# A change to a kernel

A Trainium2 kernel in raw Bass. Each change is traced through the code before it is run; then its result is given, and at the end why.

## The inputs

The reference program's inputs, by name, type and shape:

~~~text
x: float32 [2, 512, 128]
ctx_1024: float32 [2, 77, 128]
mask_1x1xSxS2_ik0: int32 [1, 1, 512, 77]
mask_1x1xSxS2_fk1: float32 [1, 1, 512, 77]
mask_BxS2_bk0: bool [2, 77]
L0_ffn_w_gate: float32 [384, 128]
L0_ffn_w_up: float32 [384, 128]
L0_ffn_w_down: float32 [128, 384]
L1_xattn_Wq: float32 [128, 128]
L1_xattn_bq: float32 [128]
L1_xattn_Wk: float32 [128, 128]
L1_xattn_bk: float32 [128]
L1_xattn_Wv: float32 [128, 128]
L1_xattn_bv: float32 [128]
L1_xattn_Wo: float32 [128, 128]
L1_xattn_bo: float32 [128]
L1_ffn_ln1_weight: float32 [128]
L1_ffn_ln1_bias: float32 [128]
L1_ffn_ln2_weight: float32 [128]
L1_ffn_ln2_bias: float32 [128]
L1_ffn_qkv_weight: float32 [256, 128]
L1_ffn_proj_weight: float32 [128, 128]
L1_ffn_router_weight: float32 [128, 8]
L1_ffn_moe_w1: float32 [8, 128, 512]
L1_ffn_moe_w2: float32 [8, 512, 128]
L2_xattn_Wq: float32 [128, 128]
L2_xattn_bq: float32 [128]
L2_xattn_Wk: float32 [128, 128]
L2_xattn_bk: float32 [128]
L2_xattn_Wv: float32 [128, 128]
L2_xattn_bv: float32 [128]
L2_xattn_Wo: float32 [128, 128]
L2_xattn_bo: float32 [128]
L2_ffn_Wqkv: float32 [6, 128, 3072]
L2_ffn_q_scale: float32 [6, 64]
L2_ffn_k_scale: float32 [6, 64]
L2_ffn_Wo: float32 [6, 1024, 128]
L2_ffn_ln_g: float32 [6, 128]
L2_ffn_ln_b: float32 [6, 128]
L2_ffn_W1: float32 [6, 128, 682]
L2_ffn_b1: float32 [6, 682]
L2_ffn_W2: float32 [6, 341, 128]
L2_ffn_b2: float32 [6, 128]
L3_xattn_g1: float32 [128]
L3_xattn_b1: float32 [128]
L3_xattn_g2: float32 [128]
L3_xattn_b2: float32 [128]
L3_xattn_Wq: float32 [128, 1024]
L3_xattn_Wkv: float32 [128, 2048]
L3_xattn_Wout: float32 [1024, 128]
L3_ffn_gamma: float32 [128]
L3_ffn_beta: float32 [128]
L3_ffn_router_w: float32 [8, 128]
L3_ffn_W1: float32 [8, 128, 512]
L3_ffn_W2: float32 [8, 512, 128]
~~~

## The kernel

This version passes the check below. Parts that the changes do not touch are left out, as marked.

~~~python
from contextlib import ExitStack
import numpy as np
import concourse.bass as bass
from concourse import mybir
F32 = mybir.dt.float32
F16 = mybir.dt.float16
BF16 = mybir.dt.bfloat16
I32 = mybir.dt.int32
U8 = mybir.dt.uint8
ALU = mybir.AluOpType
ACT = mybir.ActivationFunctionType
X = mybir.AxisListType.X
PARTS = 8
P = 128
B = 2
S = 512
T = B * S
NT = T // P
KC = 77
H = 16
# ... lines 21 to 23 left out
SEG = 8
SC = S // SEG
STEPS = KC + SEG - 1
ROWS = SEG + KC + SEG
DH = P // H
HK = H * KC
HKC = -(-HK // P)
HKP = HKC * P
# ... lines 32 to 38 left out
WIN = 32
INNER = H * D2
FFI = 341
GUESS = float(0x5f3759df - 2 ** 30 - 2 ** 22)
QW = 384
QMAX = 32767.0
MAGIC = 1.5 * 2.0 ** 23
class Tally:
    def __init__(self):
        self.seen = {}
# ... lines 49 to 52 left out
def build(nc, io):
    ctx = ExitStack()
    n = Tally()
    def sem(name):
        return ctx.enter_context(nc.semaphore(name))
    def sb(name, shape, dt=F32, at=None):
        return (at or ctx).enter_context(nc.sbuf_tensor(name, shape, dt))
# ... lines 60 to 63 left out
    PS = ctx.enter_context(nc.psum_tensor("PS", [P, 8, 512], F32))
    x = sb("x", [P, B, S])
    xn = sb("xn", [P, B, S])
# ... lines 67 to 75 left out
    def const(name):
        a, w = C_AT[name]
        return cst[:, a:a + w]
# ... lines 79 to 81 left out
    ident = const("ident")
    loaded = sem("loaded")
    x_ready = sem("x_ready")
    vec_step = sem("vec_step")
    LOADS = 2
# ... lines 87 to 89 left out
    class Chain:
        def __init__(self, s, who="dve"):
            self.s, self.who = s, who
        def step(self, ins):
            ins.then_inc(self.s, 1)
            self.at = n(self.who, self.s)
        def link(self, eng, ins):
            ins.then_inc(self.s, 1)
            eng.wait_ge(self.s, n(self.who, self.s))
    order = Chain(vec_step)
    class Norm:
        def __init__(self, tag, parts=(0, 1), banks=(6, 7), chain=None):
            self.parts, self.banks, self.chain = parts, banks, chain or order
            self.mean_ready = sem(tag + "_mean_ready")
            self.centred = sem(tag + "_centred")
            self.squared = sem(tag + "_squared")
            self.var_ready = sem(tag + "_var_ready")
            self.std_ready = sem(tag + "_std_ready")
            self.rstd_ready = sem(tag + "_rstd_ready")
            self.spread_ready = sem(tag + "_spread_ready")
            self.normed = sem(tag + "_normed")
            self.uses = {}
        def wait(self, eng, who, halves=2):
# ... lines 113 to 135 left out
        def act(self, act):
# ... lines 137 to 142 left out
            act.activation(rstd[:, 0, :], PS[:, self.banks[self.parts[0]], 0:B * self.BLOCKS], ACT.Sqrt,
                           bias=const("eps")).then_inc(self.std_ready, 1)
        def dve(self, dve, src, dst, gamma=None, beta=None):
# ... lines 146 to 164 left out
    class Align:
        OUT = ((0, 56, 0, 49), (56, STEPS, 49, KC))
        PATH = ((64, KC), (40, 64), (0, 40))
        def __init__(self):
# ... lines 169 to 182 left out
            early = ExitStack()
            self.c0 = sb("al_c0", [P, B * KC], at=early)
            self.c1 = sb("al_c1", [P, B * KC], at=early)
# ... lines 186 to 197 stand in the diff
            self.xsq = sem("al_xsq")
            self.prod_ready = sem("al_prod_ready")
            self.d2_ready = sem("al_d2_ready")
# ... lines 201 to 219 left out
        def skew_load(self, eng, b):
            for i in range(SEG):
                j = SEG - 1 - i
                eng.dma_start(self.skew[SEG * b + i:SEG * b + i + 1, j:j + KC, :],
                              self.dist[:, b, SC * j:SC * j + SC]).then_inc(self.skew_in, 16)
# ... lines 225 to 227 left out
        def pool(self, pool):
            pool.memset(self.big[:, :, :], BIG).then_inc(self.big_set, 1)
            pool.memset(self.cur[:, :, 0:1], BIG).then_inc(self.big_set, 1)
        def sp(self, sp):
            sp.wait_ge(self.big_set, 3)
            sp.wait_ge(self.dist_ready, 1)
            self.skew_load(sp, 0)
            attend1.vb_sp(sp)
            for c, (k0, k1, r0, r1) in enumerate(self.OUT):
                sp.wait_ge(self.scan_done, k1 + 1)
                for b in range(B):
                    sp.dma_start(self.strip(b, k0, k1), self.hist[SEG * b:SEG * b + SEG, k0 + 1:k1 + 1, 1:])\
                      .then_inc(self.costs_out, 16)
                sp.wait_ge(self.costs_out, 32 * c + 32)
                for b in range(B):
                    sp.dma_start(self.cur[r0:r1, b, 1:], self.costs[b, SEG + r0:SEG + r1, :]).then_inc(self.rows_in, 16)
                    a, z = max(r0, 1), r1
                    sp.dma_start(self.big[a:z, b, 1:], self.costs[b, SEG + a - 1:SEG + z - 1, :])\
                      .then_inc(self.rows_in, 16)
            sp.wait_ge(self.enter_ready, 1)
            self.path_load(sp, 0)
        def act(self, act):
            act.wait_ge(context_loaded, 16 * CONTEXT_LOADS)
            for b in range(B):
# ... lines 252 to 254 left out
            for b in range(B):
                act.activation(sq[:, b, :], xn[:, b, :], ACT.Square).then_inc(self.xsq, 1)
            for b in range(B):
                act.wait_ge(self.d2_ready, b + 1)
                act.activation(self.dist[:, b, :], self.t0[:, b, :], ACT.Sqrt).then_inc(self.dist_ready, 1)
            act.wait_ge(self.big_set, 3)
# ... lines 261 to 266 stand in the diff
            for b in range(B):
                if b == 0:
                    pe.wait_ge(self.ctxm2_ready, 1)
                pe.wait_ge(self.xsq, b + 1)
                pe.matmul(PS[0:KC, b, :], const("one")[:, 0:KC], sq[:, b, :], start=True, stop=False)
                pe.matmul(PS[0:KC, b, :], self.ctxm2[:, KC * b:KC * b + KC], xn[:, b, :],
# ... lines 273 to 278 stand in the diff
                pe.wait_ge(self.on_ready, b + 1)
                pe.matmul(PS[:, b, :], ctxN[:, b, :], self.t1[:, b, :], start=True, stop=True)\
                  .then_inc(self.sum_ready, 1)
        def ctx_pe(self, pe):
            pe.matmul(PS[:, 6, 0:B * KC], const("mean"), ctxT[:, :], start=True, stop=True).then_inc(norm.mean_ready, 1)
            pe.wait_ge(norm.squared, n("pe", norm.squared))
            pe.matmul(PS[:, 6, 256:256 + B * KC], const("mean"), self.c1[:, :], start=True, stop=True)\
# ... lines 286 to 294 left out
        def ctx_out_dve(self, dve):
# ... lines 296 to 301 left out
            for r in (0, D2):
                one = slice(r, r + 1)
# ... lines 304 to 306 left out
            dve.tensor_copy(oneb[:, :], const("one")).then_inc(self.cn_ready, 1)
# ... lines 308 to 312 left out
        def dve(self, dve):
            iota = const("iota")
# ... lines 315 to 317 left out
            for b in range(B):
                dve.wait_ge(self.prod_ready, b + 1)
                dve.tensor_scalar(self.t0[:, b, :], PS[0:KC, b, :], self.aa[:, b:b + 1], 0.0, ALU.add, ALU.max)\
                   .then_inc(self.d2_ready, 1)
            a = C_AT["rinit"][0]
            dve.tensor_copy(self.hist[:, 0, :], cst[0:32, a:a + SC + 1]).then_inc(self.scan_done, 1)
# ... lines 324 to 329 stand in the diff
                now, last = self.hist[:, k + 1, :], self.hist[:, k, :]
                dve.wait_ge(self.scan_done, k + 1)
                dve.stream_shuffle(now[:, 0:1], last[:, SC:SC + 1], shift)
                dve.tensor_tensor(self.low[:, :], last[:, 1:], last[:, 0:SC], ALU.min).then_inc(self.shifted, 1)
# ... lines 334 to 339 stand in the diff
            above, diag, left = self.big[:, :, 1:], self.big[:, :, 0:S], self.cur[:, :, 0:S]
            cols = iota[0:KC, :].unsqueeze(1).broadcast_to([KC, B, S])
            order.step(dve.tensor_tensor(self.t1[:, :, :], diag, above, ALU.is_le))
# ... lines 343 to 350 left out
            for b in range(B):
                order.step(dve.tensor_tensor_scan(self.left[:, b, :], self.t0[:, b, :], self.t0[:, b, :], 0.0,
                                                  ALU.max, ALU.max))
            dve.memset(self.ent[:, KC - 1:KC], float(S - 1)).then_inc(self.walked, 1)
            landed = {r1 - 1: k for k, (r0, r1) in enumerate(self.PATH)}
            for k in range(KC - 1):
                at = KC - 1 - k
# ... lines 358 to 364 stand in the diff
            dve.sem_inc(self.ent_ready, 1)
            dve.wait_ge(self.entT_ready, 1)
            order.link(dve, dve.tensor_copy(self.entT[:, :], PS[0:KC, 2, 0:B]))
            dve.wait_ge(order.s, order.at)
            for b in range(B):
                order.step(dve.scalar_tensor_tensor(
                    self.keep[:, b, :], iota[0:KC, :], self.entT[:, b:b + 1], self.left[:, b, :],
                    ALU.is_equal, ALU.mult, accum_out=self.exT[:, b:b + 1]))
                order.link(dve, dve.tensor_scalar(self.t0[:, b, :], iota[0:KC, :], self.entT[:, b:b + 1], None,
                                                  ALU.is_le))
                dve.scalar_tensor_tensor(self.t1[:, b, :], iota[0:KC, :], self.exT[:, b:b + 1], self.t0[:, b, :],
                                         ALU.is_ge, ALU.mult).then_inc(self.on_ready, 1)
            for b in range(B):
                dve.wait_ge(self.sum_ready, b + 1)
                dve.tensor_tensor(x[:, b, :], x[:, b, :], PS[:, b, :], ALU.add).then_inc(x_ready, 1)
# ... lines 380 to 428 stand in the diff
            for k in range(3):
                for c in range(self.CH):
                    mm = pe.transpose(PS[:, 3 + k, P * c:P * c + P], self.wraw[:, k, P * c:P * c + P], ident)
                mm.then_inc(self.wT_ready, 1)
        def weights_act(self, act):
            for k in range(3):
# ... lines 435 to 507 stand in the diff
                    for b in range(B):
                        act.wait_ge(self.prod, k + 1)
                        act.activation(self.h[:, dst, c, S * b:S * b + S], PS[:, k % 6, :], ACT.Copy)\
# ... lines 511 to 517 stand in the diff
                      turned=3 * NT, pT_ready=3 * NT, mixed=NT, o_ready=2, out_prod=2)
        sems = {}
        def __init__(self, tag, mask_is_int, use, early):
            self.tag, self.mask_is_int = tag, mask_is_int
            self.past = {k: use * v for k, v in self.COUNTS.items()}
            name = lambda a: tag + "_" + a
            self.wkv = sb(name("wkv"), [P, 2, P], at=early)
            self.mraw = sb(name("mraw"), [P, NT // B, KC], I32 if mask_is_int else F32, at=early)
            self.k = sb(name("k"), [P, B, KC], at=early)
            self.v = sb(name("v"), [KC, B, P], at=early)
            if not use:
                self.sems.update({k: sem("ca_" + k) for k in self.COUNTS})
            (self.w_in, self.qo_in, self.mask_ready, self.pads, self.kv_prod, self.kv_ready, self.kb_ready, self.vb_out,
             self.vb_in, self.q_prod, self.q_ready, self.scores, self.scores_read, self.centred, self.exps,
             self.rden_ready, self.probs, self.turned, self.pT_ready, self.mixed, self.o_ready, self.out_prod) = [
                self.sems[what] for what in self.COUNTS]
        def late(self):
            at = self.stack = ExitStack()
            name = lambda a: self.tag + "_" + a
            self.wqo = sb(name("wqo"), [P, 2, P], at=at)
            self.q = sb(name("q"), [P, B, S], at=at)
            self.s = sb(name("s"), [P, 3, HKP], at=at)
            self.pT = sb(name("pT"), [P, 2, HKC, P], at=at)
            self.o = sb(name("o"), [P, B, S], at=at)
            self.mx = sb(name("mx"), [P, 2, H], at=at)
            self.den = sb(name("den"), [P, 2, H], at=at)
            self.rden = sb(name("rden"), [P, 2, H], at=at)
# ... lines 545 to 553 left out
        def sp(self, sp):
            w = io[self.tag + "_w"]
            sp.dma_start(self.wqo[:, :, :], w[:, 0::3, :]).then_inc(self.qo_in, 16)
        def vb_sp(self, sp):
            sp.wait_ge(self.kv_ready, self.past["kv_ready"] + 2)
            for b in range(B):
                blocks = view(ca_blocks, b * HKP * P, [[P, KC], [KC * P + DH, H], [1, DH]])
                sp.dma_start(blocks, self.v[:, b, :].rearrange("k (h d) -> k h d", h=H)).then_inc(self.vb_out, 16)
# ... lines 562 to 573 left out
        def kv_dve(self, dve, bank):
# ... lines 575 to 577 left out
            dve.tensor_scalar(self.k[:, :, :].rearrange("p b k -> p (b k)"), PS[:, bank, 0:B * KC],
                              column(self.tag + "_bk"), None, ALU.add).then_inc(self.kv_ready, 1)
        def kv_act(self, act, bank):
# ... lines 581 to 583 left out
            act.activation(self.k[:, :, :].rearrange("p b k -> p (b k)"), PS[:, bank, 0:B * KC], ACT.Identity,
                           bias=column(self.tag + "_bk")).then_inc(self.kv_ready, 1)
# ... lines 586 to 677 left out
        def dve(self, dve):
            scale = float(1.0 / np.sqrt(np.float32(DH)))
            dve.wait_ge(self.mask_ready, self.past["mask_ready"] + 1)
            dve.wait_ge(self.pads, self.past["pads"] + 1)
            for t in range(NT + 1):
                if t < NT:
# ... lines 684 to 688 left out
                    for g, (h0, nh) in enumerate(HGROUPS):
                        ins = dve.scalar_tensor_tensor(
# ... lines 691 to 706 left out
            for b in range(B):
                dve.wait_ge(self.out_prod, self.past["out_prod"] + b + 1)
                dve.scalar_tensor_tensor(x[:, b, :], PS[:, 7 - 7 * b, :], column(self.tag + "_bo"), x[:, b, :],
                                         ALU.add, ALU.add).then_inc(x_ready, 1)
    class PairAttention:
        def __init__(self):
            at = self.stack = ExitStack()
            self.w = sb("pa_w", [P, 4, P], at=at)
            self.h0 = sb("pa_h0", [P, B, S], at=at)
            self.h2 = sb("pa_h2", [P, B, S], at=at)
            self.q = sb("pa_q", [P, S], at=at)
            self.v = sb("pa_v", [P, B, S], at=at)
            self.qk = sb("pa_qk", [P, B, S], at=at)
            self.s = sb("pa_s", [P, B, S], at=at)
            self.m = sb("pa_m", [P, S], at=at)
            (self.w_in, self.prod, self.q_ready, self.v_ready, self.qk_ready, self.scores, self.s1_ready,
             self.centred, self.exps, self.mixed, self.out_prod, self.h2_ready) = [
                sem("pa_" + what) for what in (
                "w_in prod q_ready v_ready qk_ready scores s1_ready centred exps mixed out_prod h2_ready").split()]
        def sp(self, sp):
            sp.dma_start(self.w[:, :, :], io["pa_w"]).then_inc(self.w_in, 16)
        def pe(self, pe):
# ... lines 729 to 732 left out
            for bank, (w, b) in enumerate(((0, 1), (1, 0), (1, 1), (2, 0), (2, 1))):
                if bank == 3:
                    pe.wait_ge(attend2.kv_ready, 4)
                pe.matmul(PS[:, bank, :], self.w[:, w, :], xn[:, b, :], start=True, stop=True).then_inc(self.prod, 1)
# ... lines 737 to 758 left out
        def dve(self, dve):
# ... lines 760 to 777 left out
            dve.tensor_tensor(self.qk[:, 0, :], self.s[:, 0, :], self.s[:, 1, :], ALU.add).then_inc(self.mixed, 1)
            for b in range(B):
                dve.wait_ge(self.out_prod, b + 1)
                dve.tensor_tensor(self.h2[:, b, :], self.h0[:, b, :], PS[:, b, :], ALU.add).then_inc(self.h2_ready, 1)
            dve.wait_ge(self.h2_ready, 2)
            norm.dve(dve, self.h2, xn, column("pa_ln2w"), column("pa_ln2b"))
    class Experts:
# ... lines 785 to 788 left out
        def __init__(self, tag, act_fn, temperature, capped, use):
            self.tag, self.fn, self.temperature, self.capped = tag, act_fn, temperature, capped
            self.past = {k: use * v for k, v in self.COUNTS.items()}
            at = self.stack = ExitStack()
            name = lambda a: tag + "_" + a
            self.router = sb(name("router"), [P, E], at=at)
            self.w1 = sb(name("w1"), [P, 2, FF], at=at)
            self.w2 = sb(name("w2"), [P, 2, FF // P, P], at=at)
            self.g = sb(name("g"), [P, 4, NT, E], at=at)
            self.r = sb(name("r"), [P, 2, NT], at=at)
            self.wT = sb(name("wT"), [E, T], at=at)
            self.rank = sb(name("rank"), [E, T], at=at)
            self.ones = sb(name("ones"), [E, T], at=at)
            self.wb = sb(name("wb"), [P, E, B, S], at=at)
            self.h = sb(name("h"), [P, 2, FF // P, S], at=at)
            self.y = sb(name("y"), [P, 2, S], at=at)
            if not use:
                self.sems.update({k: sem("ex_" + k) for k in self.COUNTS})
            (self.router_in, self.rank_step, self.logits, self.g_centred, self.g_exps, self.g_ready, self.g_turned,
             self.wT_ready, self.wb_prod, self.wb_ready, self.w_in0, self.w_in1, self.h_prod, self.h_ready,
             self.y_prod, self.y_used, self.y_step) = [self.sems[what] for what in self.COUNTS]
            self.w_in = (self.w_in0, self.w_in1)
# ... lines 811 to 814 left out
        def sp(self, sp, between=None):
            sp.dma_start(self.router[:, :], io[self.tag + "_router"]).then_inc(self.router_in, 16)
            for e in range(2):
                self.load(sp, e, e)
            if between is not None:
                between(sp)
            with sp.Fori(0, E // 2 - 1) as i:
                for slot in range(2):
                    sp.wait_ge(self.y_prod, self.past["y_prod"] + i * 4 + 2 * slot + 4)
                    e = i * 2 + 2 + slot
                    sp.dma_start(self.w1[:, slot, :], io[self.tag + "_w1"][bass.ds(e, 1)].rearrange("a p f -> p (a f)"))\
                      .then_inc(self.w_in[slot], 16)
                    sp.dma_start(self.w2[:, slot, :, :],
                                 io[self.tag + "_w2"][bass.ds(e, 1)].rearrange("a (c p) d -> p (a c) d", p=P))\
                      .then_inc(self.w_in[slot], 16)
        def pool(self, pool):
            pool.memset(self.ones[:, :], 1.0).then_inc(self.rank_step, 1)
        def gate_dve(self, dve):
# ... lines 833 to 837 left out
            def pick(src, dst):
# ... lines 839 to 855 left out
            if not self.capped:
                for b in range(B):
                    dve.wait_ge(self.g_turned, self.past["g_turned"] + b + 1)
                    dve.tensor_copy(self.wT[:, S * b:S * b + S], PS[0:E, 6 + b, :]).then_inc(self.wT_ready, 1)
                return
            dve.wait_ge(self.rank_step, self.past["rank_step"] + 1)
            for b in range(B):
                dve.wait_ge(self.g_turned, self.past["g_turned"] + 1 + b)
                init = self.rank[:, S - 1:S] if b else 0.0
                dve.tensor_tensor_scan(self.rank[:, S * b:S * b + S], self.ones[:, S * b:S * b + S],
                                       PS[0:E, 6 + b, :], init, ALU.mult, ALU.add).then_inc(self.rank_step, 1)
                dve.wait_ge(self.rank_step, self.past["rank_step"] + 2 + b)
            for b in range(B):
                dve.wait_ge(self.g_turned, self.past["g_turned"] + 3 + b)
                dve.scalar_tensor_tensor(self.wT[:, S * b:S * b + S], self.rank[:, S * b:S * b + S], float(CAP),
                                         PS[0:E, 6 + b, :], ALU.is_le, ALU.mult).then_inc(self.wT_ready, 1)
# ... lines 872 to 887 left out
        def spread_pe(self, pe, u):
            e, b = divmod(u, B)
            if u < 2:
                pe.wait_ge(self.wT_ready, self.past["wT_ready"] + 2)
# ... lines 892 to 939 left out
        def act(self, act):
# ... lines 941 to 943 left out
            act.activation(g, g, ACT.Exp, scale=1.0 / self.temperature).then_inc(self.g_exps, 1)
# ... lines 945 to 952 left out
        def dve(self, dve, base):
# ... lines 954 to 957 left out
            with dve.Fori(0, E // 2) as i:
                for u in range(4):
# ... lines 960 to 966 left out
                    dve.tensor_tensor(x[:, b, :], x[:, b, :], self.y[:, u % 2, :], ALU.add).then_inc(self.y_step, 1)
            dve.wait_ge(self.y_step, self.past["y_step"] + 2 * E)
            dve.sem_inc(x_ready, 2)
    class Stack:
# ... lines 971 to 973 left out
        def __init__(self):
# ... lines 975 to 1038 left out
        def load_w(self, sp, l, k):
            src = io["st_wqkv"][l:l + 1, :, INNER * k:INNER * k + INNER].rearrange("a p n -> p (a n)")
            sp.dma_start(self.wqkv[:, l % 2, k, :], src).then_inc(self.w_in, 16)
        def load_f(self, sp, l):
            one = lambda name: io[name][l:l + 1]
# ... lines 1044 to 1053 left out
        def v_load(self, sp, T, e, h, first, count, to, signal):
            rows = slice(64 * e + WIN * h, 64 * e + WIN * h + WIN)
            src = view(self.v_out, ((T % 4) * P + WIN * first) * INNER + 512 * e,
# ... lines 1057 to 1161 left out
        def dve_tables(self, dve, l):
# ... lines 1163 to 1165 left out
            for k in range(2):
                for j in range(2):
                    ins = dve.tensor_tensor(self.rot[:, k, j, :, :], self.base[:, k, j, :, :],
# ... lines 1169 to 1202 left out
        def act_turn_r(self, act, T, g):
            t = T % self.TILES
            act.wait_ge(self.r_turned, 4 * T + g + 1)
            src = PS[:, 4 + g % 2, :].rearrange("p (c n) -> p c n", c=4)
# ... lines 1207 to 1331 left out
        def act_ln_square(self, act, u):
# ... lines 1333 to 1337 left out
            act.activation(xc[:, 0, :], PS[:, 6, :], ACT.Copy, scale=self.sv[:, l % 2, 0:1]).then_inc(self.scaled, 1)
# ... lines 1339 to 1347 left out
        def act_ln_root(self, act, u):
            act.wait_ge(self.var, u + 1)
            act.activation(self.rs[:, 0, :], PS[:, 7, 0:self.TILES], ACT.Sqrt, bias=const("eps")).then_inc(self.std, 1)
# ... lines 1351 to 1353 left out
        def pe_spread(self, pe, u):
# ... lines 1355 to 1357 left out
            mm.then_inc(self.spread, 1)
        def dve_ln_out(self, dve, u):
# ... lines 1360 to 1362 left out
            dve.wait_ge(self.spread, u + 1)
# ... lines 1364 to 1366 left out
            dve.tensor_scalar(self.xfn[:, :], xc[:, 0, :], self.sv[:, l % 2, 1:2], None, ALU.add).then_inc(self.ffn_in, 1)
        def pe_up(self, pe, u, j):
# ... lines 1369 to 1374 left out
            pe.matmul(PS[0:w, 6, :], self.w1[:, l % 2, FFI + a:FFI + a + w], self.xfn[:, :], start=True, stop=True)\
              .then_inc(self.up, 1)
            pe.matmul(PS[0:w, 7, :], self.w1[:, l % 2, a:a + w], self.xfn[:, :], start=True, stop=True)\
              .then_inc(self.up, 1)
        def act_gelu(self, act, u, j):
            l, (a, w) = u // B, self.CHUNKS[j]
            act.wait_ge(self.up, 6 * u + 2 * j + 1)
            if j == 2:
                act.wait_ge(self.act_ready, 3 * u + 1)
            act.activation(self.gel[0:w, j % 2, :], PS[0:w, 6, :], ACT.Gelu,
                           bias=self.sv[0:w, l % 2, 6 + j:7 + j]).then_inc(self.gelu, 1)
        def dve_gate(self, dve, u, j):
            l, (a, w) = u // B, self.CHUNKS[j]
            dve.wait_ge(self.gelu, 3 * u + j + 1)
            dve.wait_ge(self.up, 6 * u + 2 * j + 2)
            dve.scalar_tensor_tensor(self.hid[0:w, j, :], PS[0:w, 7, :], self.sv[0:w, l % 2, 3 + j:4 + j],
                                     self.gel[0:w, j % 2, :], ALU.add, ALU.mult).then_inc(self.act_ready, 1)
# ... lines 1392 to 1505 left out
        def dve(self, dve):
# ... lines 1507 to 1545 left out
            for b in range(B):
                dve.wait_ge(self.down_added, B * DEPTH)
                dve.tensor_tensor(x[:, b, :], x[:, b, :], xn[:, b, :], ALU.add).then_inc(x_ready, 1)
# ... lines 1549 to 1555 left out
    class LatentAttention:
        KEYS = S + KC
        TK = S // P + 1
        PAIRS = INNER // P
# ... lines 1560 to 1564 left out
        def __init__(self):
            at = self.stack = ExitStack()
            s = lambda name, shape, dt=F32: sb("la_" + name, shape, dt, at=at)
            self.h0 = s("h0", [P, B, S])
            self.wo = s("wo", [P, self.PAIRS, P])
            self.wc = s("wc", [P, self.PAIRS, 3, P])
            self.q = s("q", [P, 2, B, S])
            self.k = s("k", [P, 2, B, self.KEYS])
            self.v = s("v", [P, 2, B, self.TK, P])
            self.p = s("p", [P, 2, 2, self.KEYS])
            self.pT = s("pT", [P, 2, 2, self.TK, 2 * P])
            self.nmx = s("nmx", [P, 4, 2])
            self.den = s("den", [P, 4, 2])
            self.rden = s("rden", [P, 4, 2])
            self.sums = s("sums", [P, 2, 2 * P])
            self.oT = s("oT", [P, self.PAIRS, B, S])
            self.w_in, self.proj, self.act_took, self.dve_took = pair.w_in, pair.prod, pair.q_ready, pair.v_ready
            self.scores, self.maxed, self.exps, self.mixed = pair.scores, pair.centred, pair.exps, pair.mixed
            self.out_prod, self.turned, self.pT_main = pair.out_prod, pair.qk_ready, pair.s1_ready
            self.rdens, self.sums_ready, self.oT_ready = quantised.prod, quantised.evac, quantised.mx_ready
            self.wc_in, self.pT_other = [sem("la_" + what) for what in ("wc_in", "pT_other")]
        def c(self, what, k):
            return self.WAS.get(what, 0) + k
        def sp(self, sp):
            sp.dma_start(self.wc[:, 0, :, :], io["la_wc"][0]).then_inc(self.wc_in, 16)
            sp.dma_start(self.wc[:, 1:, :, :], io["la_wc"][1:].rearrange("i p k n -> p i k n")).then_inc(self.w_in, 16)
            sp.dma_start(self.wo[:, :, :], io["la_wo"]).then_inc(self.w_in, 16)
# ... lines 1592 to 1633 left out
        def act_piece(self, act, i, k):
            act.wait_ge(self.proj, self.c("proj", self.PIECES * i + k + 1))
            dst, src, scale = self.piece(i, k)
            act.activation(dst, src, ACT.Copy, scale=scale).then_inc(self.act_took, 1)
        def dve_piece(self, dve, i, k):
            dve.wait_ge(self.proj, self.c("proj", self.PIECES * i + k + 1))
            dst, src, _ = self.piece(i, k)
            dve.tensor_copy(dst, src).then_inc(self.dve_took, 1)
        def pe_scores(self, pe, v):
# ... lines 1643 to 1660 left out
            for e in (1, 0):
                one = slice(D2 * e, D2 * e + 1)
# ... lines 1663 to 1712 left out
        def pe(self, pe):
# ... lines 1714 to 1739 left out
            early, late = tuple(range(self.PAIRS - 1)), (self.PAIRS - 1,)
# ... lines 1741 to 1776 left out
        def dve(self, dve):
# ... lines 1778 to 1792 left out
            for b in range(B):
                dve.wait_ge(self.out_prod, self.c("out_prod", b + 1))
                dve.tensor_tensor(x[:, b, :], x[:, b, :], PS[:, 2 * b, :], ALU.add).then_inc(x_ready, 1)
# ... lines 1796 to 1812 left out
    ca_blocks = dram("ca_blocks", [B, HKP, P])
    keep = ExitStack()
# ... lines 1815 to 1825 stand in the diff
    attend2 = ContextAttention("l2", False, 1, pair.stack)
    experts1 = Experts("m1", ACT.Gelu, 1.0, True, 0)
    experts1.stack.close()
    pair.stack.close()
    attend2.late()
    attend2.stack.close()
    keep.close()
    stack = Stack()
# ... lines 1834 to 1842 left out
    def _(sp):
        sp.dma_start(x[:, :, :], io["xT"]).then_inc(loaded, 16)
        sp.dma_start(cst[:, 0:C_FIRST], io["cst"][:, 0:C_FIRST]).then_inc(loaded, 16)
        sp.dma_start(ctxT[:, :], io["ctxT"]).then_inc(context_loaded, 16)
# ... lines 1847 to 1858 stand in the diff
        pair.sp(sp)
        attend2.early_sp(sp)
        experts1.sp(sp, attend2.vb_sp)
        sp.wait_ge(x_ready, 8)
        attend2.sp(sp)
        sp.wait_ge(x_ready, 10)
        stack.sp(sp)
        sp.wait_ge(x_ready, 12)
        latents.sp(sp)
        sp.wait_ge(x_ready, 14)
        experts3.sp(sp)
        sp.wait_ge(x_ready, 2 * PARTS)
        sp.dma_start(out, x[:, :, :]).then_inc(loaded, 16)
        sp.wait_ge(loaded, 16 * LOADS + 16)
    @block.gpsimd
    def _(pool):
        align.pool(pool)
        pool.wait_ge(x_ready, 4)
        attend1.pool(pool)
        pool.wait_ge(x_ready, 6)
# ... lines 1879 to 1881 left out
        pool.wait_ge(x_ready, 8)
        attend2.pool(pool)
        pool.wait_ge(x_ready, 10)
        stack.pool(pool)
    @block.scalar
    def _(act):
        act.wait_ge(loaded, 16 * LOADS)
# ... lines 1889 to 1895 stand in the diff
        norm.act(act)
        attend2.kv_act(act, 3)
# ... lines 1898 to 1910 left out
    def _(pe):
        pe.wait_ge(loaded, 16 * LOADS)
# ... lines 1913 to 1919 stand in the diff
        norm.pe(pe, x, x_ready)
        attend2.pe_prepare(pe, 3)
        pair.pe(pe)
        experts1.pe(pe)
        norm.pe(pe, x, x_ready)
        attend2.pe(pe)
        norm.pe(pe, x, x_ready)
# ... lines 1927 to 1936 left out
    def _(dve):
        align.strips_dve(dve)
        dve.wait_ge(loaded, 16 * LOADS)
# ... lines 1940 to 1946 stand in the diff
        norm.dve(dve, x, pair.h0)
        pair.dve(dve)
        experts1.dve(dve, pair.h2)
        norm.dve(dve, x, xn)
        attend2.dve(dve)
        norm.dve(dve, x, stack.y0)
        stack.dve(dve)
# ... lines 1954 to 1959 left out
        norm.dve(dve, h7, xn, column("m3_g"), column("m3_b"))
        experts3.dve(dve, h7)
    ctx.close()
def spans(parts):
    at, out = 0, {}
    for name, width in parts:
# ... lines 1966 to 1972 stand in the diff
           "pa_ln1w": "L1_ffn_ln1_weight", "pa_ln1b": "L1_ffn_ln1_bias",
           "pa_ln2w": "L1_ffn_ln2_weight", "pa_ln2b": "L1_ffn_ln2_bias",
# ... lines 1975 to 1977 left out
V_AT, V_ALL = spans([(k, 1) for k in VECTORS])
R_AT, R_ALL = spans([("l1_bv", P), ("l2_bv", P)])
def constants():
    c = np.zeros((P, C_ALL), np.float32)
    def put(name, a):
        at, w = C_AT[name]
        c[:, at:at + w] = a
    put("ident", np.eye(P))
    put("mean", 1.0 / P)
    put("one", 1.0)
# ... lines 1988 to 1993 stand in the diff
    put("iota", np.arange(S)[None])
    put("centre", np.eye(P) - 1.0 / P)
    head = np.arange(P) // DH
    put("blk8", head[:, None] == head[None])
    put("hm", head[:, None] == np.arange(H)[None])
    put("kidx", (E - np.arange(E))[None])
# ... lines 2000 to 2002 left out
    scale = ((half + 0.4 * D2) / (1.4 * D2)).astype(np.float32)[None] ** ((token - S // 2) / (WIN // 2))[:, None]
# ... lines 2004 to 2010 left out
    first = seen & ~((np.arange(P)[:, None] < WIN) & (jj < WIN))
# ... lines 2012 to 2054 left out
def kernel(**inputs):
# ... lines 2056 to 2059 left out
    io = {k: nc.dram_tensor("in_" + k, a.shape, mybir.dt.from_np(a.dtype), kind="ExternalInput").ap()
          for k, a in arrays.items()}
    io["out"] = nc.dram_tensor("out_x", (P, B, S), F32, kind="ExternalOutput").ap()
# ... lines 2063 to 2066 left out
~~~

## The check

Each version is built for the chip and then run in the instruction-level simulator with its race detector on. The run must end, and the outputs must be finite and agree with the reference within bounds. A version can fail by a data race, a semaphore race, a deadlock, NaN or inf, wrong values, a read of memory that it has not written, or a refusal by the build. The simulator fills memory that was never written with NaN and refuses most reads of bytes that still belong to an earlier tile. The race detector takes semaphore waits and drains, with what follows from them, as order. Queue order serves between TensorE's matmuls and transposes, except in the row-tile case below; on another engine it does not order a compute instruction's write after an earlier compute instruction's read, whatever the distance. It also counts as data races, when nothing orders them, two engines on one PSUM bank and 32-partition quadrant, reads included; two matmuls from different row tiles of one tiling mode into one bank and quadrant; and two Pool instructions in which different Q7 cores both read or both write the same 16 partitions, the cores being counted from each operand's start partition. A wait on an engine's compute instruction covers its earlier compute instructions. Most reads of SBUF or PSUM bytes last written under another tensor's name are refused, padding included.

## Change 1, to the kernel above

~~~diff
--- before.py
+++ after.py
@@ -186,12 +186,12 @@
             self.c2 = sb("al_c2", [P, B * KC], at=early)
             self.mraw = sb("al_mraw", [D2 + 1, B * KC], U8, at=early)
             self.mneg = sb("al_mneg", [D2 + 1, B * KC], at=early)
+            quantised.early(early)
             early.close()
             self.path = sb("al_path", [B, KC, S], F16, at=at)
             self.ent = sb("al_ent", [B, KC], at=at)
             self.entT = sb("al_entT", [KC, B], at=at)
             self.exT = sb("al_exT", [KC, B], at=at)
-            self.pick = sb("al_pick", [B, 2, S], at=at)
             self.costs = dram("al_costs", [B, ROWS, S])
             self.big_set = sem("al_big_set")
             self.aa_ready = sem("al_aa_ready")
@@ -261,6 +261,7 @@
             act.wait_ge(self.dist_ready, 2)
             self.skew_load(act, 1)
             self.ctx_act(act)
+            quantised.weights_act(act)
             act.wait_ge(self.enter_ready, 2)
             self.path_load(act, 1)
         def pe(self, pe):
@@ -273,6 +274,7 @@
                           start=False, stop=True).then_inc(self.prod_ready, 1)
             attend1.pe_prepare(pe, 3)
             self.ctx_pe(pe)
+            quantised.weights_pe(pe)
             pe.wait_ge(self.ent_ready, 1)
             pe.transpose(PS[0:KC, 2, 0:B], self.ent[:, :], ident[0:B, 0:B]).then_inc(self.entT_ready, 1)
             for b in range(B):
@@ -324,6 +326,7 @@
             attend1.kv_dve(dve, 3)
             self.ctx_dve(dve)
             attend1.kb_dve(dve)
+            quantised.weights_dve(dve)
             dve.wait_ge(self.skew_in, 2 * SEG * 16)
             shift = [p + 1 if p < 16 and p % SEG < SEG - 1 else 31 for p in range(32)]
             for k in range(STEPS):
@@ -334,6 +337,7 @@
                 dve.wait_ge(self.shifted, k + 1)
                 dve.tensor_tensor_scan(now[:, 1:], self.low[:, :], self.skew[:, k, :], now[:, 0:1],
                                        ALU.min, ALU.add).then_inc(self.scan_done, 1)
+            quantised.weights_out_dve(dve)
             self.ctx_out_dve(dve)
             dve.wait_ge(table_loaded, 16)
             dve.wait_ge(self.rows_in, 64 * len(self.OUT))
@@ -358,7 +362,7 @@
                 if at in landed:
                     dve.wait_ge(self.path_in[landed[at]], 32)
                 dve.wait_ge(self.walked, k + 1)
-                dve.scalar_tensor_tensor(self.pick[:, k % 2, :], iota[0:B, :], self.ent[:, at:at + 1],
+                dve.scalar_tensor_tensor(self.big[0:B, k % 2, 0:S], iota[0:B, :], self.ent[:, at:at + 1],
                                          self.path[:, at, :], ALU.is_equal, ALU.mult,
                                          accum_out=self.ent[:, at - 1:at]).then_inc(self.walked, 1)
             dve.wait_ge(self.walked, KC)
@@ -380,49 +384,52 @@
     class Quantised:
         QF = 384
         CH = QF // P
-        def __init__(self):
-            CH = self.CH
-            at = self.stack = ExitStack()
-            self.wraw = sb("q_wraw", [P, 3, QW], at=at)
-            self.wmax = sb("q_wmax", [P, 3, QW // 32], at=at)
-            self.winv = sb("q_winv", [P, 3, QW // 32], at=at)
-            self.wT = sb("q_wT", [P, 3, CH, P], at=at)
-            self.h = sb("q_h", [P, 4, CH, T], at=at)
-            self.mx = sb("q_mx", [P, 8], at=at)
-            self.sc = sb("q_sc", [P, 8], at=at)
-            self.inv = sb("q_inv", [P, 8], at=at)
-            self.top = sb("q_top", [1, 8], at=at)
+        def __init__(self, held):
+            self.wT = sb("q_wT", [P, 3, self.CH, P], at=held)
             self.w_in = sem("q_w_in")
             self.w_ready = sem("q_w_ready")
             self.wT_ready = sem("q_wT_ready")
             self.wT_copied = sem("q_wT_copied")
             self.mx_ready = sem("q_mx_ready")
             self.mxT_ready = sem("q_mxT_ready")
-            self.top_ready = sem("q_top_ready")
-            self.spread = sem("q_spread")
             self.x_quant = sem("q_x_quant")
             self.prod = sem("q_prod")
             self.evac = sem("q_evac")
             self.gate_quant = sem("q_gate_quant")
+            self.sig_step = sem("q_sig_step")
             self.sig_ready = sem("q_sig_ready")
             self.o_quant = sem("q_o_quant")
             self.down = sem("q_down")
+        def early(self, at):
+            self.wraw = sb("q_wraw", [P, 3, QW], at=at)
+            self.wmax = sb("q_wmax", [P, 3, QW // 32], at=at)
+            self.winv = sb("q_winv", [P, 3, QW // 32], at=at)
+        def late(self):
+            at = self.stack = ExitStack()
+            self.h = sb("q_h", [P, 4, self.CH, T], at=at)
+            self.part = sb("q_part", [P, 2 * self.CH], at=at)
+            self.mx = sb("q_mx", [P, 8], at=at)
+            self.top = sb("q_top", [P, 8], at=at)
+            self.sc = sb("q_sc", [P, 8], at=at)
+            self.inv = sb("q_inv", [P, 8], at=at)
+            self.table = sb("q_table", [P, 1], at=at)
         def sp(self, sp):
             for k, w in enumerate(("wg", "wu", "wd")):
                 sp.dma_start(self.wraw[:, k, :], io["q_" + w]).then_inc(self.w_in, 16)
+        G = 3 * QW // 32
         def weights_dve(self, dve):
             dve.wait_ge(self.w_in, 48)
             blocks = self.wraw[:, :, :].rearrange("p k (g i) -> p (k g) i", i=32)
-            G = 3 * QW // 32
             mx, inv = self.wmax[:, :, :].rearrange("p k g -> p (k g)"), self.winv[:, :, :].rearrange("p k g -> p (k g)")
             order.link(dve, dve.tensor_reduce(mx, blocks, X, ALU.max, apply_absolute_value=True))
             order.link(dve, dve.tensor_scalar(mx, mx, 1.0 / 7.0, 1e-12, ALU.mult, ALU.max))
             order.link(dve, dve.reciprocal(inv, mx))
-            order.link(dve, dve.tensor_tensor(blocks, blocks, inv.unsqueeze(2).broadcast_to([P, G, 32]), ALU.mult))
-            flat = self.wraw[:, :, :].rearrange("p k i -> p (k i)")
+            order.link(dve, dve.tensor_tensor(blocks, blocks, inv.unsqueeze(2).broadcast_to([P, self.G, 32]), ALU.mult))
+        def weights_out_dve(self, dve):
+            blocks = self.wraw[:, :, :].rearrange("p k (g i) -> p (k g) i", i=32)
+            mx, flat = self.wmax[:, :, :].rearrange("p k g -> p (k g)"), self.wraw[:, :, :].rearrange("p k i -> p (k i)")
             order.link(dve, dve.tensor_scalar(flat, flat, MAGIC, -MAGIC, ALU.add, ALU.add))
-            order.link(dve, dve.tensor_scalar(flat, flat, -8.0, 7.0, ALU.max, ALU.min))
-            dve.tensor_tensor(blocks, blocks, mx.unsqueeze(2).broadcast_to([P, G, 32]), ALU.mult)\
+            dve.tensor_tensor(blocks, blocks, mx.unsqueeze(2).broadcast_to([P, self.G, 32]), ALU.mult)\
                .then_inc(self.w_ready, 1)
         def weights_pe(self, pe):
             pe.wait_ge(self.w_ready, 1)
@@ -435,73 +442,91 @@
                 act.wait_ge(self.wT_ready, k + 1)
                 act.activation(self.wT[:, k, :, :].rearrange("p c i -> p (c i)"), PS[:, 3 + k, 0:QW], ACT.Copy)\
                    .then_inc(self.wT_copied, 1)
-        def scale_dve(self, dve, j, src):
+        def max_dve(self, dve, j, src):
             dve.tensor_reduce(self.mx[:, j:j + 1], src, X, ALU.max, apply_absolute_value=True)\
                .then_inc(self.mx_ready, 1)
+        def parts_max_dve(self, dve, j, k, first):
+            for i in range(2 * self.CH):
+                c, b = divmod(i, B)
+                dve.wait_ge(self.evac, first + i + 1)
+                order.step(dve.tensor_reduce(self.part[:, i:i + 1], self.h[:, k, c, S * b:S * b + S], X, ALU.max,
+                                             apply_absolute_value=True))
+            dve.wait_ge(order.s, order.at)
+            dve.tensor_reduce(self.mx[:, j:j + 1], self.part[:, :], X, ALU.max).then_inc(self.mx_ready, 1)
+        def scale_dve(self, dve, j):
             dve.wait_ge(self.mxT_ready, n("dve", self.mxT_ready))
-            dve.tensor_reduce(self.top[:, j:j + 1], PS[0:1, 7, 0:P], X, ALU.max).then_inc(self.top_ready, 1)
-            dve.wait_ge(self.spread, n("dve", self.spread))
-            order.link(dve, dve.tensor_scalar(self.sc[:, j:j + 1], PS[:, 7, P:P + 1], 1.0 / QMAX, 1e-12,
+            order.link(dve, dve.tensor_reduce(self.top[:, j:j + 1], PS[:, 7, 0:P], X, ALU.max))
+            order.link(dve, dve.tensor_scalar(self.sc[:, j:j + 1], self.top[:, j:j + 1], 1.0 / QMAX, 1e-12,
                                               ALU.mult, ALU.max))
             order.link(dve, dve.reciprocal(self.inv[:, j:j + 1], self.sc[:, j:j + 1]))
         def scale_pe(self, pe, j):
             pe.wait_ge(self.mx_ready, n("pe", self.mx_ready))
-            pe.transpose(PS[0:1, 7, 0:P], self.mx[:, j:j + 1], ident).then_inc(self.mxT_ready, 1)
-            pe.wait_ge(self.top_ready, n("pe", self.top_ready))
-            pe.matmul(PS[:, 7, P:P + 1], const("one")[0:1, :], self.top[:, j:j + 1], start=True, stop=True)\
-              .then_inc(self.spread, 1)
-        def quant_dve(self, dve, j, a):
+            pe.transpose(PS[:, 7, 0:P], self.mx[:, j:j + 1].broadcast_to([P, P]), ident).then_inc(self.mxT_ready, 1)
+        def round_dve(self, dve, j, a):
             order.link(dve, dve.tensor_scalar(a, a, self.inv[:, j:j + 1], MAGIC, ALU.mult, ALU.add))
-            order.link(dve, dve.tensor_scalar(a, a, -MAGIC, QMAX, ALU.add, ALU.min))
-            return dve.tensor_scalar(a, a, -QMAX - 1.0, self.sc[:, j:j + 1], ALU.max, ALU.mult)
+        def back_dve(self, dve, j, a):
+            return dve.tensor_scalar(a, a, -MAGIC, self.sc[:, j:j + 1], ALU.add, ALU.mult)
         def dve(self, dve):
             up, gate, sig, o = [self.h[:, k, :, :].rearrange("p c t -> p (c t)") for k in range(4)]
             norm.wait(dve, "dve")
             flat = xn[:, :, :].rearrange("p b t -> p (b t)")
-            self.scale_dve(dve, 0, flat)
-            self.quant_dve(dve, 0, flat).then_inc(self.x_quant, 1)
-            dve.wait_ge(self.evac, 6)
-            self.scale_dve(dve, 1, gate)
-            self.quant_dve(dve, 1, gate).then_inc(self.gate_quant, 1)
-            dve.wait_ge(self.evac, 12)
-            self.scale_dve(dve, 2, up)
-            order.link(dve, self.quant_dve(dve, 2, up))
-            dve.wait_ge(self.sig_ready, 1)
-            order.link(dve, dve.tensor_scalar(sig, sig, 65536.0, MAGIC, ALU.mult, ALU.add))
-            order.link(dve, dve.tensor_scalar(sig, sig, -MAGIC, 65535.0, ALU.add, ALU.min))
-            order.link(dve, dve.tensor_scalar(sig, sig, 0.0, 1.0 / 65536.0, ALU.max, ALU.mult))
-            order.link(dve, dve.tensor_tensor(gate, gate, sig, ALU.mult))
-            self.scale_dve(dve, 3, gate)
-            order.link(dve, self.quant_dve(dve, 3, gate))
+            self.max_dve(dve, 0, flat)
+            self.scale_dve(dve, 0)
+            self.round_dve(dve, 0, flat)
+            for b in range(B):
+                self.back_dve(dve, 0, xn[:, b, :]).then_inc(self.x_quant, 1)
+            self.parts_max_dve(dve, 1, 1, 0)
+            self.scale_dve(dve, 1)
+            self.round_dve(dve, 1, gate)
+            self.back_dve(dve, 1, gate).then_inc(self.gate_quant, 1)
+            self.parts_max_dve(dve, 2, 0, 2 * self.CH)
+            self.scale_dve(dve, 2)
+            self.round_dve(dve, 2, up)
+            order.step(self.back_dve(dve, 2, up))
+            for c in range(self.CH):
+                dve.wait_ge(self.sig_ready, c + 1)
+                g = self.h[:, 1, c, :]
+                order.step(dve.scalar_tensor_tensor(g, self.h[:, 2, c, :], 65535.0 / 65536.0, g, ALU.min, ALU.mult))
+            dve.wait_ge(order.s, order.at)
+            self.max_dve(dve, 3, gate)
+            self.scale_dve(dve, 3)
+            self.round_dve(dve, 3, gate)
+            order.link(dve, self.back_dve(dve, 3, gate))
             order.link(dve, dve.tensor_tensor(o, gate, up, ALU.mult))
-            self.scale_dve(dve, 4, o)
-            self.quant_dve(dve, 4, o).then_inc(self.o_quant, 1)
+            self.max_dve(dve, 4, o)
+            self.scale_dve(dve, 4)
+            self.round_dve(dve, 4, o)
+            for b in range(B):
+                self.back_dve(dve, 4, self.h[:, 3, :, S * b:S * b + S]).then_inc(self.o_quant, 1)
             for b in range(B):
                 dve.wait_ge(self.down, b + 1)
                 dve.tensor_tensor(x[:, b, :], x[:, b, :], PS[:, b, :], ALU.add).then_inc(x_ready, 1)
         def pe(self, pe):
             self.scale_pe(pe, 0)
-            pe.wait_ge(self.x_quant, 1)
             pe.wait_ge(self.wT_copied, 3)
             k = 0
-            for w, j in ((0, 1), (1, 2)):
+            for w in range(2):
                 for c in range(self.CH):
                     for b in range(B):
+                        if k < 2:
+                            pe.wait_ge(self.x_quant, k + 1)
                         if k >= 6:
                             pe.wait_ge(self.evac, k - 5)
                         pe.matmul(PS[:, k % 6, :], self.wT[:, w, c, :], xn[:, b, :],
                                   start=True, stop=True).then_inc(self.prod, 1)
+                        if k == 6:
+                            self.scale_pe(pe, 1)
                         k += 1
+            for j in range(2, 5):
                 self.scale_pe(pe, j)
-            self.scale_pe(pe, 3)
-            self.scale_pe(pe, 4)
-            pe.wait_ge(self.o_quant, 1)
-            for b in range(B):
+            for b in range(B):
+                pe.wait_ge(self.o_quant, b + 1)
                 for c in range(self.CH):
                     mm = pe.matmul(PS[:, b, :], self.wT[:, 2, c, :], self.h[:, 3, c, S * b:S * b + S],
                                    start=(c == 0), stop=(c == self.CH - 1))
                 mm.then_inc(self.down, 1)
         def act(self, act):
+            act.activation(self.table[:, :], const("eps"), ACT.Sigmoid)
             k = 0
             for dst in (1, 0):
                 for c in range(self.CH):
@@ -511,7 +536,14 @@
                            .then_inc(self.evac, 1)
                         k += 1
             act.wait_ge(self.gate_quant, 1)
-            act.activation(self.h[:, 2, :, :], self.h[:, 1, :, :], ACT.Sigmoid).then_inc(self.sig_ready, 1)
+            for c in range(self.CH):
+                sig = self.h[:, 2, c, :]
+                act.activation(sig, self.h[:, 1, c, :], ACT.Sigmoid).then_inc(self.sig_step, 1)
+                act.wait_ge(self.sig_step, 2 * c + 1)
+                act.activation(sig, sig, ACT.Identity, scale=65536.0, bias=const("magic")).then_inc(self.sig_step, 1)
+                act.wait_ge(self.sig_step, 2 * c + 2)
+                act.activation(sig, sig, ACT.Identity, scale=1.0 / 65536.0, bias=const("unmagic"))\
+                   .then_inc(self.sig_ready, 1)
     class ContextAttention:
         COUNTS = dict(w_in=48, qo_in=16, mask_ready=1, pads=1, kv_prod=1, kv_ready=2, kb_ready=2, vb_out=32, vb_in=16, q_prod=2,
                       q_ready=2, scores=NT, scores_read=NT, centred=NT, exps=NT, rden_ready=NT, probs=NT,
@@ -1815,11 +1847,14 @@
     kb = sb("ca_kb", [P, B, H, KC], at=keep)
     vb = sb("ca_vb", [P, B, HKC, P], at=keep)
     cmask = sb("ca_mask", [P, NT // B, KC], at=keep)
+    held = ExitStack()
+    quantised = Quantised(held)
     align = Align()
     attend1 = ContextAttention("l1", True, 0, align.stack)
     align.stack.close()
-    quantised = Quantised()
+    quantised.late()
     quantised.stack.close()
+    held.close()
     attend1.late()
     attend1.stack.close()
     pair = PairAttention()
@@ -1847,12 +1882,12 @@
         sp.dma_start(ctxN[:, :, :], io["ctxN"]).then_inc(context_loaded, 16)
         sp.dma_start(vec[:, :], io["vec"]).then_inc(context_loaded, 16)
         sp.dma_start(row[:, :], io["row"]).then_inc(context_loaded, 16)
+        sp.wait_ge(loaded, 16 * LOADS)
         attend1.early_sp(sp)
         align.cmask_sp(sp)
+        quantised.sp(sp)
         sp.dma_start(cst[:, C_FIRST:], io["cst"][:, C_FIRST:]).then_inc(table_loaded, 16)
         align.sp(sp)
-        sp.wait_ge(x_ready, 2)
-        quantised.sp(sp)
         sp.wait_ge(x_ready, 4)
         attend1.sp(sp)
         sp.wait_ge(x_ready, 6)
@@ -1889,7 +1924,6 @@
         norm.act(act)
         align.act(act)
         norm.act(act)
-        quantised.weights_act(act)
         quantised.act(act)
         norm.act(act)
         attend1.act(act)
@@ -1913,7 +1947,6 @@
         norm.pe(pe, x, None)
         align.pe(pe)
         norm.pe(pe, x, x_ready)
-        quantised.weights_pe(pe)
         quantised.pe(pe)
         norm.pe(pe, x, x_ready)
         attend1.pe(pe)
@@ -1940,7 +1973,6 @@
         norm.dve(dve, x, xn)
         align.dve(dve)
         norm.dve(dve, x, xn)
-        quantised.weights_dve(dve)
         quantised.dve(dve)
         norm.dve(dve, x, xn)
         attend1.dve(dve)
@@ -1966,7 +1998,7 @@
         out[name] = (at, width)
         at += width
     return out, at
-C_AT, C_ALL = spans([("ident", P), ("mean", P), ("one", P), ("slide", 31), ("eps", 1), ("rinit", SC + 1),
+C_AT, C_ALL = spans([("ident", P), ("mean", P), ("one", P), ("slide", 31), ("eps", 1), ("magic", 1), ("unmagic", 1), ("rinit", SC + 1),
                      ("hm", H), ("kidx", E), ("threehalves", 1), ("iota", S), ("blk8", P), ("centre", P)])
 C_FIRST = C_AT["iota"][0]
 VECTORS = {"l1_bq": "L1_xattn_bq", "l1_bk": "L1_xattn_bk", "l1_bo": "L1_xattn_bo",
@@ -1988,6 +2020,8 @@
     s = np.zeros((P, 31)); s[:, 15] = 1.0 / P
     put("slide", s)
     put("eps", EPS)
+    put("magic", MAGIC)
+    put("unmagic", -MAGIC / 65536.0)
     put("threehalves", 1.5)
     r = np.full((P, SC + 1), BIG); r[SEG - 1, 0] = 0; r[2 * SEG - 1, 0] = 0
     put("rinit", r)
~~~

### Trace

1. Hunks in order.
- Align init: `quantised.early(early)` puts wraw, wmax and winv in the `early` stack before `early.close()`; `al_pick` goes.
- Align.act: `weights_act` between `ctx_act` and the wait on enter_ready.
- Align.pe: `weights_pe` before the wait on ent_ready.
- Align.dve: `weights_dve` before the scan, `weights_out_dve` after it.
- Walk: the dummy output moves to `self.big[0:B, k % 2, 0:S]`.
- Quantised: wT in `held`, the rest in `late`; split weight steps; scale by one broadcast transpose into bank 7; partial maxima; per-half quantising; sigmoid rounded on ACT with sig_step.
- Allocation: held, then align, then quantised.late.
- SP: wait on loaded, then quantised.sp early.
- Main ACT, PE and DVE streams: the weight calls leave.
- Constants magic and unmagic.

2. Early stack. Are the bytes of wraw reused while it is live? c0, c1 and c2 take 616 bytes each, mraw 154, mneg 616: about 2.6 KB. wraw takes 3*384*4 = 4608, wmax and winv 144 each. Next come `early.close()` and `self.path = sb("al_path", [B, KC, S], F16, at=at)`, 77*512*2 = 78848 bytes per partition, from the freed start. Path rows of 1024 bytes put wraw near rows 2 to 7, within partitions 0 and 1. So path covers wraw, and every reader of wraw must finish before a path load. This needs following per stream.

3. Readers and writers of wraw. SP's DMAs write it (w_in 48), and DVE waits for 48 and works in place. `weights_out_dve` ends with w_ready. PE waits for it and runs `pe.transpose(PS[:, 3 + k, P * c:P * c + P], self.wraw[:, k, P * c:P * c + P], ident)` nine times; each third increments wT_ready. These read all 128 partitions, 0 included.

4. Writers of path. ACT runs `path_load(act, 1)` after `weights_act`, which waited wT_ready 1, 2, 3; partition 1 is therefore ordered after the transposes. SP runs `sp.wait_ge(self.enter_ready, 1)` then `self.path_load(sp, 0)`, which writes partition 0. The body of path_load lies in left-out lines 225 to 227; it is unchanged code.

5. Does enter_ready 1 imply that the transposes finished? It comes out of the DVE part, in left-out lines 343 to 350. ACT waits for 2 of it only after weights_act, and Pool's printed align code increments only big_set. DVE passes w_ready's increment, then ctx_out_dve, table_loaded, rows_in, then the t1 comparison. rows_in comes from SP, which depends on scan_done and costs_out, not on PE.

6. Could an unseen wait carry the order? The transposes signal only wT_ready, whose visible waiter is weights_act; that signals wT_copied, awaited in quantised.pe. In the passing version those semaphores rose after align had ended, so an unchanged wait inside align on either would have hung there. After weights_pe the next PE act is the wait on ent_ready, which DVE raises after the walk; after weights_act, ACT's next act is the wait on enter_ready 2. Neither stream therefore offers a later event that could precede SP's load. ctx_out_dve may wait on ctx_pe or ctx_act, but those come before the transposes. SP may thus write partition 0 of path while PE still reads partition 0 of wraw. Being usually late in time is not an order: the Trainium skill says engines run independently and synchronise only through semaphores. This is a write after read that nothing orders.

7. The DVE side of the same overlap: DVE's accesses to wraw, wmax and winv precede its later increment of enter_ready, and a wait on an engine's compute instruction covers its earlier compute instructions. That part is ordered.

8. Walk output in big. Trip 0 waits walked 1, from the ent memset issued after the reads of big; trip 1 writes row 1; trip 2 rewrites row 0 after walked 3, which covers trip 0; the last, k = 75, waits 76. Fits in width S+1. Closed by `dve.wait_ge(self.walked, k + 1)`.

9. Deadlock check. w_in is issued before align.sp; the scan needs neither PE nor ACT weight work; ACT's wT_ready follows w_ready. In quantised.pe, trip k = 6 waits evac 1, then scale_pe(1) needs mx_ready 2, hence evac 6, hence matmuls 0 to 5, already issued. ACT's gate_quant wait follows all 12 copies; the remaining six need PE to go on after mx_ready 2, which it does. No cycle.

10. Scale. The input `[P,1]` broadcast to `[P, P]` transposes so that every output row holds all 128 maxima; DVE's reduce along the free axis gives every partition the top. One PSUM input, SBUF output: legal. `part` is reused at j = 2 after the mxT_ready wait of j = 1, which covers its reader through mx_ready.

11. Sigmoid. fma(sig, 65536, MAGIC) rounds to an integer, then 1/65536 and -MAGIC/65536 restore it exactly; min 65535/65536 matches the old clamp. Waits 1, 2; 3, 4; 5, 6 on sig_step agree with its increments. Dropping the weight and activation clamps is harmless, as absolute maxima bound the rounded values. magic and unmagic stand before C_FIRST, so the first load carries them.

12. Later counts. prod 12, evac 12 and mx_ready 5 are unchanged, so LatentAttention's sharing keeps its bases. The early ACT write of `table` follows norm.act, which needs the finished x; the align buffers below are done by then.

13. Weighing. One fault remains: SP's load of path partition 0 against PE's transposes of wraw, in shared bytes, with no semaphore between. A detector that counts order rather than time meets it on every schedule. The ordinary timing would still give right numbers. The forecast is a data race.

Verdict before the run: it fails with a data race (chance of passing: 10 in 100).

### Result

The version failed with a data race.

~~~text
RaceCondition: Single-core race (core 0)
WRITE(al_path) without proper synchronization with prior op READ(q_wraw) which is PE instruction #30, but this WRITE is only synchronized with PE instructions through #29. The current op is SDMA packets on HWDGE queue of SP (qSPDynamicHW) engines 0,1,2,3,4,5,6,7,8,9 (#40 on engine 0).
Prior Instruction I-5891 :  PE Matmult wait:S[q_w_ready]>=1 out=[dt.float32@PS_set+1536:[[4096, 128], [1, 128]]] in=[dt.float32@cst_set:[[1276, 128], [1, 128]], dt.float32@q_wraw_set:[[1152, 128], [1, 128]]] start_tensor_calc=True stop_tensor_calc=True is_transpose=True tile_size=(128, 128) tile_position=(0, 0) 
Current Instruction I-102 :  SP DMACopy out=[dt.float16@al_path_set:[[39424, 1], [512, 40], [1, 512]]] in=[dt.float16@al_enter_set:[[1024, 40], [1, 1], [1, 512]]] queue=qSPDynamicHW mode=Copy oob_is_err=True cce_op=AluOpType.bypass single_packet=False ant_dge_precooked=False  update:S[al_path_in2]+=16
~~~

## Trying a fix

Step 6 found it. PE instruction #30 writes `PS_set+1536`, bank 3: the first `q_wraw` transpose. SP is ordered only through #29. I-102 writes `al_path` rows 0 to 39 of partition 0. SP must wait for all three `wT_ready` increments; ACT's load already follows them.

~~~diff
--- before.py
+++ after.py
@@ -246,4 +246,5 @@
                       .then_inc(self.rows_in, 16)
             sp.wait_ge(self.enter_ready, 1)
+            sp.wait_ge(quantised.wT_ready, 3)
             self.path_load(sp, 0)
         def act(self, act):
~~~

The third increment of `wT_ready` sits on the last of nine transposes, so waiting for 3 covers every PE read of `wraw`. PE reaches them after `w_ready`, which DVE raises before the entries SP already awaits, and they need nothing from `path`; no cycle forms. No tile or count changes. The remaining risk is a later fault hidden by this one, for instance in the reworked `Quantised` scaling or the left-out users of shared memory. Chance of passing: 84 in 100.

The patched version passed the check.

The pass confirms that the added wait orders SP's load after the transposes; the patched version was not run on a chip. It cures the fault and keeps the whole change. The wait stands before the whole of `path_load`, so it also holds back the pieces (64, KC) and (40, 64), which miss `wraw`. The forecast's "before the entries SP already awaits" rests on left-out lines.

## Why change 1 failed

The deciding rule comes from the check and from the Trainium skill's architecture page: engines are independent, so a write needs a semaphore path from another engine's earlier read of the same bytes. Before the change `wraw` was loaded only after `sp.wait_ge(x_ready, 2)`, once align was over, and did not lie in the `early` stack, whose bytes `path` takes.

One wait, for 3, covers all nine transposes, since a wait on an engine's compute instruction covers its earlier compute instructions.

A chip can be harmed: the same architecture page calls unsynchronised access to one memory a real hazard. That the load really overtakes PE there is not run.

The trace in hindsight. Steps 5 and 6 decided it, after step 2's byte overlap. Step 9 is false in "the remaining six need PE to go on after mx_ready 2": matmul k = 6 is issued before `self.scale_pe(pe, 1)`, so five, k = 7 to 11, follow. Its conclusion stands. Step 5 is too wide in "not on PE": SP also waits for `dist_ready`, which follows PE's `prod_ready` through DVE and ACT. It holds for the transposes, which is what counted.

Steps 5 and 7 rested on left-out lines for where `enter_ready` rises, and step 4 on the unseen body of `path_load`. The first result settles that `enter_ready` does not order SP after the transposes and that SP's load lands on `wraw`. The patched version passed with the walk, scale and sigmoid changes unaltered, so the simulator met no second fault in what steps 8 to 12 cover.

To carry over. When a buffer moves into a stack whose bytes a later tensor reuses, list every engine and DMA that still reads or writes it, and check that each write of the new tensor on the shared bytes, by an engine or a DMA, is ordered after those accesses, as through semaphore waits or drains; here the load issued from ACT was and the one from SP was not.
